# A change to a kernel

A Trainium2 kernel in raw Bass. Each change is traced through the code before it is run; then its result is given, and at the end why.

## The inputs

From the reference program:

~~~python
kernel_name = 'mk_macaron_d1_jaxref_r8_71a774'
~~~

The reference program's inputs, by name, type and shape:

~~~text
L0_attn_x: float32 [2, 2048, 256]
L0_attn_conv_w: float32 [3, 256, 192]
L0_attn_conv_b: float32 [192]
L0_attn_wq: float32 [64, 8, 64]
L0_attn_bq: float32 [8, 64]
L0_attn_wk: float32 [64, 8, 64]
L0_attn_bk: float32 [8, 64]
L0_attn_wv: float32 [64, 8, 64]
L0_attn_bv: float32 [8, 64]
L0_attn_wo: float32 [8, 64, 64]
L0_attn_bo: float32 [64]
L0_attn_proj_w: float32 [64, 256]
L0_attn_proj_b: float32 [256]
L0_ffn_gate_up_proj: float32 [8, 352, 256]
L0_ffn_down_proj: float32 [8, 256, 176]
L0_ffn_router_w: float32 [8, 256]
~~~

## The kernel

This version passes the check below. Parts that the changes do not touch are left out, as marked.

~~~python
from contextlib import ExitStack
import numpy as np
import concourse.bass as bass
from concourse import mybir
ALU = mybir.AluOpType
ACT = mybir.ActivationFunctionType
AX = mybir.AxisListType
F32 = mybir.dt.float32
F32R = mybir.dt.float32r
BF16 = mybir.dt.bfloat16
I32 = mybir.dt.int32
P = 128
BATCH, SEQ, D = 2, 2048, 256
TOKENS = BATCH * SEQ
TILES = TOKENS // P
DC = D // P
E, TOPK = 8, 2
H = 176
GU = 2 * H
HW = H // 2
HC = ((0, HW), (HW, HW))
EW = DC * GU + 2 * D
SLOT_TILES = (TOPK * TOKENS + E * (P - 1)) // P
SLOT_TILES += SLOT_TILES % 2
# ... lines 25 to 30 stand in the diff
GROUPS = TILES // GROUP
BATCHED = 4
EPS = 1e-5
# ... lines 34 to 53 stand in the diff
    with ctx:
        def sb(name, shape, dt=F32):
            return ctx.enter_context(nc.sbuf_tensor(name, shape, dt))
        def pb(name, banks):
            return ctx.enter_context(nc.psum_tensor(name, [P, 512 * banks], F32))
        def sem(name):
            return ctx.enter_context(nc.semaphore(name))
        x_sb = sb("x_sb", [P, TILES * D])
        h_ring = sb("h_ring", [P, GROUP, D])
# ... lines 63 to 75 stand in the diff
        ident_bf = sb("ident_bf", [P, P], BF16)
        before_bf = sb("before_bf", [P, P], BF16)
# ... lines 78 to 84 left out
        zeros = sb("zeros", [P, TILES * E])
        keep = sb("keep", [P, TILES])
        stats = sb("stats", [P, GROUP, 6])
        mv = sb("mv", [P, GROUP, 2])
# ... lines 89 to 106 stand in the diff
        eadj = sb("eadj", [P, E])
        slot = sb("slot", [P, TOPK, TILES])
# ... lines 109 to 152 stand in the diff
        F = pb("F", 1)
        SS = pb("SS", 2)
        G = pb("G", 1)
        loaded = sem("loaded")
        made = sem("made")
# ... lines 158 to 165 stand in the diff
        last = {n: sem(f"last_{n}") for n in "g0 g1 g2 g3 combined gate".split()}
        x_in = [sem(f"x_in{g}") for g in range(GROUPS)]
        R = [dict() for _ in range(2)]
        for L in range(2):
            for n in ("logits", "picked", "diff", "expd", "counted", "tiles", "lanes", "numbered", "tabled", "table", "gate_pool",
                      "staged", "g0", "g1", "g2", "g3", "rowsT", "rowsT_hi", "rowsT_lo", "gu", "silu",
                      "hid", "hidT", "hidT_hi", "hidT_lo",
# ... lines 173 to 186 stand in the diff
        out_rows = out.rearrange("b s d -> (b s) d").rearrange("(i p) d -> p i d", p=P)
        x_view = x_sb[:, :].rearrange("p (i d) -> p i d", d=D)
        w_view = w_lo[:, :].rearrange("p (e n) -> p e n", n=EW)
# ... lines 190 to 204 stand in the diff
            if not isinstance(n, int) or n > 0:
                eng.wait_ge(sem, n)
        FIRST_TURN, LOOP_FROM, LOOP_TO, LAST_TURN = -PRE - 1, 4, TILES - PRE - 1, TILES + POST
        def turns(eng, turn, chain=None, per=0):
            for i in range(FIRST_TURN, LOOP_FROM):
                turn(i, i % 2)
            with eng.Fori(0, (LOOP_TO - LOOP_FROM) // 2) as j:
                if chain:
                    chain.enter(j, per)
                for u in range(2):
                    turn(LOOP_FROM + 2 * j + u, u)
            if chain:
                chain.leave((LOOP_TO - LOOP_FROM) // 2)
            for i in range(LOOP_TO, LAST_TURN):
                turn(i, i % 2)
# ... lines 220 to 227 left out
                step(s, s, 0)
        def is_tile(s):
# ... lines 230 to 235 stand in the diff
        @block.sync
        def _(sp):
# ... lines 238 to 258 left out
            def store_y(L):
# ... lines 260 to 262 left out
                with sp.Fori(0, SLOT_TILES // RING) as j:
                    for u in range(RING):
                        sp.wait_ge(r["y_sb"], RING * j + u + 1 + 2)
                        sp.dma_start(y_dram[bass.ds((RING * j + u) * P, P), :], y_sb[:, u, :]
                                     ).then_inc(r[f"st{u}"], 16)
                for u in range(RING):
# ... lines 269 to 274 stand in the diff
            store_second()
            end_phase(sp, 3)
# ... lines 277 to 285 left out
        def _(pool):
            made_n = [0]
            def const_step(ins):
                ins.then_inc(made, 1)
                made_n[0] += 1
                pool.wait_ge(made, made_n[0])
# ... lines 292 to 304 left out
            const_step(pool.memset(zeros[:, :], 0.0))
            const_step(pool.memset(keep[:, :], 1.0))
# ... lines 307 to 319 stand in the diff
                    for p in range(2):
                        pool.wait_ge(r["tiles"], 2 * j + p + 1)
                        for k in range(TOPK):
                            ins = pool.tensor_tensor(
# ... lines 324 to 327 left out
            def gather_rows(L):
                r = R[L]
                half = 2 * RING
# ... lines 331 to 351 left out
                        pool.sem_inc(z["gate"], 1)
# ... lines 353 to 357 left out
            def attention():
                t = T
                def turn(i, u):
# ... lines 361 to 366 left out
                    if there(b):
# ... lines 368 to 370 left out
                        pool.wait_ge(t["stage"], b + 1)
                        pool.sem_inc(t["gate"], 1)
                        for k in range(TOPK):
                            pool.indirect_dma_start(
# ... lines 375 to 381 stand in the diff
            end_phase(pool, 1)
# ... lines 383 to 392 left out
        def _(a):
            def experts(r):
                a.sem_inc(r["rowsT_hi"], 2)
                a.sem_inc(r["hidT_hi"], 2)
                a.sem_inc(r["y_sb"], 2)
# ... lines 398 to 426 left out
            def attention():
                t = T
                def turn(i, u):
# ... lines 430 to 452 stand in the diff
                        after(a, t["logits"], b)
                        a.activation(hT_sb[:, 0, :], A[:, D:2 * D], ACT.Copy).then_inc(t["hrT_sb"], 1)
                    if there(i + 1):
# ... lines 456 to 458 left out
                        for h in range(NH):
                            e = a.activation(pr[:, q, h, :], SS[:, h * P:(h + 1) * P], ACT.Exp,
# ... lines 461 to 467 stand in the diff
                a.preload_act_table(ACT.Copy)
                with a.Fori(0, TILES // 2) as j:
                    for p in range(2):
                        a.wait_ge(first["transposed"], 2 * j + p + 1)
                        a.activation(hT_sb[:, p, :], (A, B)[p][:, 0:D], ACT.Copy).then_inc(first["copied"], 1)
            def difference(r):
                a.wait_ge(r["diff"], 1)
                a.activation(wtmp[:, 0, :], wtmp[:, 1, :], ACT.Exp).then_inc(r["expd"], 1)
# ... lines 476 to 482 stand in the diff
            experts(R[0])
# ... lines 484 to 491 left out
        def _(v):
            st = Steps(v, dve)
# ... lines 494 to 497 left out
            v.wait_ge(const, 3)
            v.tensor_scalar(erank[:, :], iota_f[:, 0:E], -float(E), None, ALU.add).then_inc(const, 1)
            v.tensor_scalar(number[:, :], iota_f[:, 0:TILES], float(P), part_f[:, 0:1], ALU.mult, ALU.add
# ... lines 501 to 519 stand in the diff
                    for u in range(GROUP):
                        st.did(v.bn_stats(stats[:, u, :], x_tile(GROUP * g + u)))
                    st.wait()
                    v.sem_inc(passed_dve, 1)
                    for u in range(GROUP):
                        st.did(v.bn_aggr(mv[:, u, :], stats[:, u, :]))
# ... lines 526 to 532 stand in the diff
                        if g:
                            v.wait_ge(first["transposed"], GROUP * (g - 1) + u + 1)
                        v.tensor_scalar(h_ring[:, u, :], x_tile(GROUP * g + u), mv[:, u, 0:1],
                                        rstd[:, u:u + 1], ALU.subtract, ALU.mult).then_inc(first["normed"], 1)
            def add_experts(z, t, q, rows_in):
                v.wait_ge(z[f"g{q}"], rows_in)
                for k in range(TOPK):
                    st.did(v.scalar_tensor_tensor(out=x_tile(t), in0=yg[:, q, k, :], scalar=wts[:, k, bass.ds(t, 1)],
                                                  in1=x_tile(t), op0=ALU.mult, op1=ALU.add))
                    st.wait()
                v.sem_inc(z["combined"], 1)
            def last_sum():
                v.sem_inc(last["combined"], PAIRS)
# ... lines 546 to 551 left out
            def route(L, from_psum):
# ... lines 553 to 603 left out
                with v.Fori(0, TILES // BATCHED // 2) as j:
                    for p in range(2):
                        v.wait_ge(r["tabled"], 2 * j + p + 1)
                        at = bass.ds((2 * j + p) * BATCHED, BATCHED)
                        for where, onehot, width, done in ((stile, tile_oh, SLOT_TILES, "tiles"),
                                                           (slane, lane_oh, P, "lanes")):
                            for k in range(TOPK):
                                ins = v.tensor_tensor(
# ... lines 612 to 628 left out
                v.sem_inc(r["hid"], 2)
                v.sem_inc(r["rowsT_lo"], 2)
                v.sem_inc(r["hidT_lo"], 2)
# ... lines 632 to 653 left out
            def attention():
                t = T
                def stats_of(b, col):
                    st.did(v.bn_stats(stats[:, col, :], x_tile(b)))
                    st.wait()
                    v.sem_inc(passed_dve, 1)
                    st.did(v.bn_aggr(mv4[:, col, :], stats[:, col, :]))
                def turn(i, u):
                    if there(i):
                        v.wait_ge(t["exp"], i + 1)
# ... lines 664 to 696 stand in the diff
                        st.did(v.tensor_reduce(nmax[:, q, :], SS[:, :].rearrange("p (h s) -> p h s", s=P), AX.X,
# ... lines 698 to 728 stand in the diff
                        v.tensor_copy(lg[:, bass.ds(b, 1), :].rearrange("p a e -> p (a e)"), G[:, P:P + E]
# ... lines 730 to 739 stand in the diff
            route(0, True)
# ... lines 741 to 751 left out
        def _(pe):
            held_regs = [pe.alloc_register(f"weights_held{u}") for u in range(2)]
            next_regs = [pe.alloc_register(f"weights_next{u}") for u in range(RING)]
            def weights_vo():
# ... lines 756 to 762 stand in the diff
                    pe.wait_ge(z["normed"], t + 1)
# ... lines 764 to 768 left out
                def logits(p, t):
# ... lines 770 to 801 left out
            def experts(r):
# ... lines 803 to 865 left out
                with pe.Fori(0, ROUNDS) as j:
                    at = [held(reg) for reg in held_regs + next_regs]
# ... lines 868 to 873 left out
                at = [held(reg) for reg in held_regs + next_regs]
                for u in range(2, 2 + RING):
                    s = RING * ROUNDS + u
# ... lines 877 to 914 stand in the diff
                            x = pe.transpose(CC[:, h * P:(h + 1) * P], pr[:, u, h, :], ident[:, :])
                        x.then_inc(t["prT"], 1)
# ... lines 917 to 923 stand in the diff
                        x.then_inc(t["xT"], 1)
                    if there(i - POST):
                        b, q = i - POST, (u + POST) % 2
# ... lines 927 to 969 stand in the diff
            pe.wait_ge(const, 5)
            first_router()
# ... lines 972 to 978 stand in the diff
            weights_vo()
            pe.wait_ge(const, 6)
# ... lines 981 to 986 left out
def kernel(**inputs):
# ... lines 988 to 990 left out
    from concourse.bass_utils import run_bass_kernel_spmd as _run
# ... lines 992 to 998 stand in the diff
        "wvT": _np.concatenate([a["L0_attn_wv"].transpose(2, 1, 0), a["L0_attn_bv"].T.reshape(KD, NH, 1)], 2),
# ... lines 1000 to 1021 left out
~~~

## The check

Each version is built for the chip and then run in the instruction-level simulator with its race detector on. The run must end, and the outputs must be finite and agree with the reference within bounds. A version can fail by a data race, a semaphore race, a deadlock, NaN or inf, wrong values, a read of memory that it has not written, or a refusal by the build. The simulator fills memory that was never written with NaN and refuses most reads of bytes that still belong to an earlier tile.

## Change 1, to the kernel above

~~~diff
--- before.py
+++ after.py
@@ -25,6 +25,9 @@
 TAPS, W = 3, 64
 NH, KD = 8, 64
 SCALE = float(KD) ** -0.5
+CW = TAPS * 3 * W + W
+V_AT = TAPS * 2 * W
+V_END = TAPS * 3 * W
 HEAD_AT = [4 * (h % 2) + h // 2 for h in range(NH)]
 PRE, POST = 5, 3
 GROUP = 8
@@ -34,20 +37,41 @@
 MAGIC = 12582912.0
 RSQRT_SEED = float(0x5F3759DF)
 MASKED = -1e9
+class Overlay:
+    def __init__(self, tensor):
+        self.tensor, self.at = tensor, 0
+    def take(self, rows, n, width):
+        first, self.at = self.at, self.at + n * width
+        return self.tensor[0:rows, first:self.at].rearrange("p (n w) -> p n w", w=width)
 class Steps:
-    def __init__(self, eng, sem):
-        self.eng, self.sem, self.n, self.loop = eng, sem, 0, 0
+    def __init__(self, eng, sem, gate=None):
+        self.eng, self.sem, self.gate, self.n, self.loop = eng, sem, gate, 0, 0
     def did(self, instruction):
         instruction.then_inc(self.sem, 1)
         self.n += 1
     def wait(self):
         self.eng.wait_ge(self.sem, self.loop + self.n)
+        if self.gate:
+            self.eng.sem_inc(self.gate, 1)
     def enter(self, var, per_round):
         self.n0, self.per_round = self.n, per_round
         self.loop = var * per_round
     def leave(self, rounds):
         assert self.n == self.n0 + self.per_round, (self.n - self.n0, self.per_round)
         self.n, self.loop = self.n0 + rounds * self.per_round, 0
+NEWTON = 1 + 3 * 4
+def newton(eng, st, va, g, t):
+    st.did(eng.tensor_scalar(g.bitcast(I32), va.bitcast(I32), -0.5, RSQRT_SEED, ALU.mult, ALU.add))
+    st.wait()
+    for _ in range(3):
+        st.did(eng.tensor_tensor(t, g, g, ALU.mult))
+        st.wait()
+        st.did(eng.tensor_tensor(t, t, va, ALU.mult))
+        st.wait()
+        st.did(eng.tensor_scalar(t, t, -0.5, 1.5, ALU.mult, ALU.add))
+        st.wait()
+        st.did(eng.tensor_tensor(g, g, t, ALU.mult))
+        st.wait()
 def macaron_kernel(nc, x, conv_w, conv_b, wq, wk, wvT, wo, bq, bk, bo, proj_w, proj_b, gupT, dpT, rwT,
                    out, h_dram, y_dram):
     ctx = ExitStack()
@@ -63,13 +87,15 @@
         w_lo = sb("w_lo", [P, E * EW])
         w_hi = sb("w_hi", [P, E * EW], F32R)
         rw_sb = sb("rw_sb", [P, DC * E])
-        conv_sb = sb("conv_sb", [P, TAPS * DC, 3 * W])
+        conv_lo = sb("conv_lo", [P, DC, CW], F32R)
+        conv_hi = sb("conv_hi", [P, DC, CW], F32R)
         convb_sb = sb("convb_sb", [P, 2])
-        wq_sb = sb("wq_sb", [W + 1, NH * KD])
-        wk_sb = sb("wk_sb", [W + 1, NH * KD])
+        wqk_lo = sb("wqk_lo", [W + 1, 2, NH * KD], F32R)
+        wqk_hi = sb("wqk_hi", [W + 1, 2, NH * KD], F32R)
         wvT_sb = sb("wvT_sb", [KD, NH, W + 1])
         wo_sb = sb("wo_sb", [KD, NH, W])
-        vo_sb = sb("vo_sb", [W + 1, NH * W])
+        wvo_hi = sb("wvo_hi", [W + 1, NH * W], F32R)
+        wvo_lo = sb("wvo_lo", [W + 1, NH * W], F32R)
         bo_sb = sb("bo_sb", [W, 1])
         proj_sb = sb("proj_sb", [W + 1, D])
         ident = sb("ident", [P, P])
@@ -89,18 +115,21 @@
         var = sb("var", [P, GROUP])
         rstd = sb("rstd", [P, GROUP])
         nt = sb("nt", [P, GROUP])
+        shared = sb("shared", [P, 2752])
+        shared_r = sb("shared_r", [P, 2048], F32R)
         hT_sb = sb("hT_sb", [P, 2, D])
         lg = sb("lg", [P, TILES, E])
-        lg2 = sb("lg2", [P, TILES, E])
-        tmp = sb("tmp", [P, TILES, E])
+        in_routing = Overlay(shared)
+        lg2 = in_routing.take(P, TILES, E)
+        tmp = in_routing.take(P, TILES, E)
         top = sb("top", [P, TOPK, TILES])
         pick = sb("pick", [P, TOPK, TILES])
         oh = sb("oh", [P, TOPK, TILES, E])
         sel_bf = sb("sel_bf", [P, TILES * E], BF16)
         wts = sb("wts", [P, TOPK, TILES])
         wtmp = sb("wtmp", [P, 2, TILES])
-        tot = sb("tot", [P, E, TILES])
-        cum = sb("cum", [P, E, TILES])
+        tot = in_routing.take(P, E, TILES)
+        cum = in_routing.take(P, E, TILES)
         ecnt = sb("ecnt", [P, E])
         etil = sb("etil", [P, E])
         etcum = sb("etcum", [P, E])
@@ -109,44 +138,54 @@
         stile = sb("stile", [P, TOPK, TILES])
         slane = sb("slane", [P, TOPK, TILES])
         slot_i = sb("slot_i", [P, TOPK, TILES], I32)
-        eidw = sb("eidw", [1, SLOT_TILES, E])
+        eidw = in_routing.take(1, SLOT_TILES, E)
         eidf = sb("eidf", [1, SLOT_TILES])
         at_i = sb("at_i", [1, SLOT_TILES + 2], I32)
         pr = sb("pr", [P, 2, NH, P])
         number = sb("number", [P, TILES])
         lane_oh = pr[:, :, :, :].rearrange("p b (k n) s -> p b k n s", k=TOPK)
-        tile_oh = h_ring[:, :, :].rearrange("p i d -> p (i d)")[:, 0:2 * TOPK * BATCHED * SLOT_TILES].rearrange(
-            "p (b k n s) -> p b k n s", b=2, k=TOPK, n=BATCHED)
+        tile_oh = in_routing.take(P, 2 * TOPK * BATCHED, SLOT_TILES).rearrange("p (b k n) s -> p b k n s", b=2, k=TOPK)
         tok_i = sb("tok_i", [P, SLOT_TILES], I32)
         RING = 4
         PAIRS = 4
         stage = sb("stage", [P, 2, RING], I32)
-        rows = sb("rows", [P, RING, D])
-        rowsT_hi = sb("rowsT_hi", [P, 2, D], F32R)
-        rowsT_lo = sb("rowsT_lo", [P, 2, D], F32R)
-        gate = sb("gate", [P, 2, H])
-        hid = sb("hid", [P, 2, H])
-        hidT_hi = sb("hidT_hi", [HW, 2, 2 * P], F32R)
-        hidT_lo = sb("hidT_lo", [HW, 2, 2 * P], F32R)
-        y_sb = sb("y_sb", [P, RING, D])
+        in_experts, in_experts_r = Overlay(shared), Overlay(shared_r)
+        rows = in_experts.take(P, RING, D)
+        rowsT_hi = in_experts_r.take(P, 2, D)
+        rowsT_lo = in_experts_r.take(P, 2, D)
+        gate = in_experts.take(P, 2, H)
+        hid = in_experts.take(P, 2, H)
+        hidT_hi = in_experts_r.take(HW, 2, 2 * P)
+        hidT_lo = in_experts_r.take(HW, 2, 2 * P)
+        y_sb = in_experts.take(P, RING, D)
         cstage = sb("cstage", [P, PAIRS, TOPK], I32)
         yg = sb("yg", [P, PAIRS, TOPK, D])
-        xT = sb("xT", [P, 2, DC, P + TAPS - 1])
-        qT = sb("qT", [W + 1, P])
-        kT = sb("kT", [W + 1, P])
-        vT = sb("vT", [W + 1, P])
-        qh = sb("qh", [P, 512])
-        kh = sb("kh", [P, 512])
-        vo = sb("vo", [P, 2, 512])
+        in_attention, in_attention_r = Overlay(shared), Overlay(shared_r)
+        qh_hi = in_attention_r.take(P, 1, 512)[:, 0, :]
+        qh_lo = in_attention_r.take(P, 1, 512)[:, 0, :]
+        kh_hi = in_attention_r.take(P, 1, 512)[:, 0, :]
+        kh_lo = in_attention_r.take(P, 1, 512)[:, 0, :]
+        vo = in_attention.take(P, 2, 512)
+        prT = in_attention.take(P, NH, P)
+        ha = in_attention.take(P, 2, D)
+        xT_hi = sb("xT_hi", [P, 2, DC, P + TAPS - 1], F32R)
+        xT_lo = sb("xT_lo", [P, 2, DC, P + TAPS - 1], F32R)
+        vtap = sb("vtap", [W, P])
+        qkv = sb("qkv", [W, 3, P])
+        qkv_hi = sb("qkv_hi", [W + 1, 3, P], F32R)
+        qkv_lo = sb("qkv_lo", [W + 1, 3, P], F32R)
         nmax = sb("nmax", [P, 2, NH])
         psums = sb("psums", [P, 2, NH])
         prec = sb("prec", [P, 2, NH])
-        prT = sb("prT", [P, NH, P])
-        mha = sb("mha", [P, W])
         mhaT = sb("mhaT", [W + 1, P])
-        ha = sb("ha", [P, 2, D])
         hr = sb("hr", [P, 2, D])
         mv4 = sb("mv4", [P, 4, 2])
+        var4 = sb("var4", [P, 4])
+        nt4 = sb("nt4", [P, 4])
+        rstd4 = sb("rstd4", [P, 4])
+        shift4 = sb("shift4", [P, 4])
+        conv_in = yg[:, :, :, :].rearrange("p n k d -> p (n k d)")[:, 0:DC * V_END].rearrange("p (c n) -> p c n", c=DC)
+        wqk_in = h_ring[0:W + 1, :, :].rearrange("p i d -> p (i d)")[:, 0:2 * NH * KD].rearrange("p (a n) -> p a n", a=2)
         A = pb("A", 1)
         B = pb("B", 1)
         CC = pb("CC", 2)
@@ -158,8 +197,9 @@
         const = sem("const")
         phase = sem("phase")
         dve = sem("dve")
-        act = sem("act")
+        pool_steps = sem("pool_steps")
         wprep = sem("wprep")
+        late = sem("late")
         high = sem("high")
         low = sem("low")
         first = {n: sem(f"first_{n}") for n in "normed transposed copied stored".split()}
@@ -173,14 +213,15 @@
                       "y", "y_sb", "st0", "st1", "st2", "st3"):
                 R[L][n] = sem(f"r{L}_{n}")
         T = {n: sem(f"a_{n}") for n in (
-            "g0", "g1", "gate", "stage", "combined", "normed", "xT", "hrT", "xT_sb", "hrT_sb", "halo", "qk", "v",
-            "qkv_sb", "qh", "kh", "vh", "qh_sb", "kh_sb", "vo_sb", "scores", "max", "exp", "rec", "norm", "prT",
-            "prT_a", "prT_d", "mha", "mha_sb", "mhaT", "mhaT_sb", "out", "logits", "res", "lg", "routed", "stored0", "stored1")}
+            "g0", "g1", "gate", "stage", "combined", "moments", "rstd", "normed", "xT", "hrT", "xT_hi", "xT_lo",
+            "hrT_sb", "halo", "conv", "qkv", "qkv_hi", "qkv_lo", "qh", "kh", "vh", "qh_hi", "kh_hi", "heads", "vo",
+            "scores", "max", "exp", "rec", "norm", "prT", "prT_even", "prT_odd", "mha", "mhaT", "out", "logits", "res",
+            "lg", "routed", "stored0", "stored1")}
         written = sem("written")
         rw_in = sem("rw_in")
         final = sem("final")
         passed_dve = sem("passed_dve")
-        passed_pe = sem("passed_pe")
+        passed_pool = sem("passed_pool")
         ENGINES = 5
         block = ctx.enter_context(nc.Block())
         x_rows = x.rearrange("b s d -> (b s) d").rearrange("(i p) d -> p i d", p=P)
@@ -190,15 +231,20 @@
         loads = [(w_view[:, :, 0:DC * GU], gupT)]
         loads += [(w_view[0:HW, :, DC * GU + c * D:DC * GU + (c + 1) * D], dpT[o:o + w, :, :])
                   for c, (o, w) in enumerate(HC)]
-        loads += [(conv_sb[:, :, :], conv_w), (convb_sb[:, 0:1], conv_b[0:2 * W, :]),
-                  (convb_sb[0:W, 1:2], conv_b[2 * W:3 * W, :]), (wq_sb[0:W, :], wq), (wq_sb[W:W + 1, :], bq),
-                  (wk_sb[0:W, :], wk), (wk_sb[W:W + 1, :], bk), (wvT_sb[:, :, :], wvT),
+        loads += [(conv_in, conv_w), (convb_sb[:, 0:1], conv_b[0:2 * W, :]),
+                  (convb_sb[W:2 * W, 1:2], conv_b[2 * W:3 * W, :]), (wvT_sb[:, :, :], wvT),
                   (wo_sb[:, :, :], wo), (bo_sb[:, :], bo), (proj_sb[0:W, :], proj_w), (proj_sb[W:W + 1, :], proj_b)]
-        N_CONST = 10 + BATCH + 4
+        late_loads = [(wqk_in[0:W, 0, :], wq), (wqk_in[W:W + 1, 0, :], bq), (wqk_in[0:W, 1, :], wk),
+                      (wqk_in[W:W + 1, 1, :], bk)]
+        N_CONST = 10 + BATCH + 4 + 1 + 2 * DC
         def weight_parts():
             for e in range(E):
                 for rows_of, cols in ((P, slice(e * EW, e * EW + DC * GU)), (HW, slice(e * EW + DC * GU, (e + 1) * EW))):
-                    yield w_lo[0:rows_of, cols], w_hi[0:rows_of, cols]
+                    yield w_lo[0:rows_of, cols], w_hi[0:rows_of, cols], w_lo[0:rows_of, cols].bitcast(F32R)
+            for c in range(DC):
+                yield conv_in[:, c, :], conv_hi[:, c, 0:V_END], conv_lo[:, c, 0:V_END]
+            for n in range(2):
+                yield wqk_in[:, n, :], wqk_hi[:, n, :], wqk_lo[:, n, :]
         def x_tile(t):
             return x_sb[:, bass.ds(t * D, D)]
         def after(eng, sem, n):
@@ -230,6 +276,8 @@
             return not isinstance(s, int) or 0 <= s < SLOT_TILES
         def there(b):
             return not isinstance(b, int) or 0 <= b < TILES
+        def upto(n):
+            return min(n, TILES) if isinstance(n, int) else n
         def end_phase(eng, k):
             eng.drain().then_inc(phase, 1)
             eng.wait_ge(phase, ENGINES * (k + 1))
@@ -269,6 +317,8 @@
                     sp.wait_ge(r[f"st{u}"], 16 * (SLOT_TILES // RING + 1))
             store_first()
             end_phase(sp, 0)
+            for dst, src in late_loads:
+                sp.dma_start(dst, src).then_inc(late, 16)
             end_phase(sp, 1)
             store_y(0)
             end_phase(sp, 2)
@@ -307,13 +357,19 @@
             for b in range(1, BATCH + 1):
                 edge = b * TILES // BATCH - 1
                 const_step(pool.memset(keep[:, edge:edge + 1], 0.0))
-            for t in (qT, kT, vT, mhaT):
-                const_step(pool.memset(t[W:W + 1, :], 1.0))
+            const_step(pool.memset(mhaT[W:W + 1, :], 1.0))
+            const_step(pool.memset(qkv[:, :, :], 1.0))
+            const_step(pool.tensor_copy(qkv_hi[W:W + 1, :, :], qkv[0:1, :, :]))
+            const_step(pool.memset(qkv[:, :, :], 0.0))
+            const_step(pool.tensor_copy(qkv_lo[W:W + 1, :, :], qkv[0:1, :, :]))
+            for c in range(DC):
+                for part in (conv_hi, conv_lo):
+                    const_step(pool.tensor_copy(part[:, c, V_END:], zeros[:, 0:W]))
             assert made_n[0] == N_CONST
             def low_parts():
-                for n, (whole, hi) in enumerate(weight_parts()):
+                for n, (whole, hi, lo) in enumerate(weight_parts()):
                     pool.wait_ge(high, n + 1)
-                    pool.tensor_tensor(whole.bitcast(F32R), whole, hi.bitcast(F32), ALU.subtract).then_inc(low, 1)
+                    pool.tensor_tensor(lo, whole, hi.bitcast(F32), ALU.subtract).then_inc(low, 1)
             def numbers(L):
                 r = R[L]
                 with pool.Fori(0, TILES // BATCHED // 2) as j:
@@ -375,7 +431,21 @@
                                 out=yg[:, q, k, :], out_offset=None, in_=y_dram[:, :],
                                 in_offset=bass.IndirectOffsetOnAxis(ap=cstage[:, q, k:k + 1], axis=0)
                             ).then_inc(t[f"g{q}"], 16)
-                turns(pool, turn)
+                    if u == 1:
+                        pool.wait_ge(t["moments"], i - FIRST_TURN + 1)
+                        after(pool, t["normed"], upto(i + 4))
+                        after(pool, t["routed"], upto(i - 2))
+                        pool.sem_inc(passed_pool, 1)
+                        steps.did(pool.tensor_scalar(var4[:, :], mv4[:, :, 1], EPS, None, ALU.add))
+                        steps.wait()
+                        newton(pool, steps, var4[:, :], rstd4[:, :], nt4[:, :])
+                        steps.did(pool.tensor_tensor(shift4[:, :], mv4[:, :, 0], rstd4[:, :], ALU.mult))
+                        steps.wait()
+                        steps.did(pool.tensor_scalar(shift4[:, :], shift4[:, :], -1.0, None, ALU.mult))
+                        steps.wait()
+                        pool.sem_inc(t["rstd"], 2)
+                steps = Steps(pool, pool_steps, passed_pool)
+                turns(pool, turn, steps, 3 + NEWTON)
             end_phase(pool, 0)
             low_parts()
             numbers(0)
@@ -430,23 +500,45 @@
                     if there(i + 1):
                         b, q = i + 1, (u + 1) % 2
                         a.wait_ge(t["qh"], b + 1)
-                        a.activation(qh[:, :], CC[:, 0:512], ACT.Copy, scale=SCALE).then_inc(t["qh_sb"], 1)
+                        a.activation(qh_hi, CC[:, 0:512], ACT.Copy, scale=SCALE).then_inc(t["qh_hi"], 1)
+                        a.wait_ge(t["kh"], b + 1)
+                        a.activation(kh_hi, CC[:, 512:1024], ACT.Copy).then_inc(t["kh_hi"], 1)
                         a.wait_ge(t["vh"], b + 1)
-                        a.activation(vo[:, q, :], F[:, :], ACT.Copy).then_inc(t["vo_sb"], 1)
+                        a.activation(vo[:, q, :], F[:, :], ACT.Copy).then_inc(t["vo"], 1)
+                    if u == 0 and (there(i + 4) or there(i - POST) or there(i - POST + 1)):
+                        a.wait_ge(t["rstd"], i - FIRST_TURN)
+                        for b, dst, done, col in ((i + 3, ha, t["normed"], 0), (i - POST, hr, t["routed"], 2)):
+                            for k in range(2):
+                                if not there(b + k):
+                                    continue
+                                if col == 0:
+                                    after(a, t["xT"], b + k - 1)
+                                    place = 1 - k
+                                else:
+                                    after(a, t["hrT"], b + k - 1)
+                                    after(a, t[f"stored{k}"], 8 * (b - 1 if k == 0 else b + 1))
+                                    place = k
+                                a.activation(dst[:, place, :], x_tile(b + k), ACT.Identity,
+                                             bias=shift4[:, col + k:col + k + 1],
+                                             scale=rstd4[:, col + k:col + k + 1]).then_inc(done, 1)
+                    if there(i + 2):
+                        a.wait_ge(t["qkv"], i + 3)
+                        a.activation(qkv_hi[0:W, :, :], qkv[:, :, :], ACT.Copy).then_inc(t["qkv_hi"], 1)
                     if there(i):
                         a.wait_ge(t["prT"], i + 1)
-                        a.activation(prT[:, 0:4, :], CC[:, 0:512].rearrange("p (h n) -> p h n", h=4),
-                                     ACT.Copy).then_inc(t["prT_a"], 1)
+                        for half, done in enumerate(("prT_even", "prT_odd")):
+                            a.activation(prT[:, 4 * half:4 * half + 4, :],
+                                         CC[:, 512 * half:512 * (half + 1)].rearrange("p (h n) -> p h n", h=4),
+                                         ACT.Copy).then_inc(t[done], 1)
                     if there(i + 3):
                         b, q = i + 3, (u + 3) % 2
                         a.wait_ge(t["xT"], b + 1)
                         if there(i - POST):
                             a.wait_ge(t["hrT"], i - POST + 1)
-                        after(a, t["qk"], b - 1)
-                        after(a, t["v"], b - 1)
+                        after(a, t["conv"], b - 1)
                         after(a, t["halo"], b - 1)
-                        a.activation(xT[:, q, :, TAPS - 1:], A[:, 0:D].rearrange("p (c n) -> p c n", c=DC),
-                                     ACT.Copy).then_inc(t["xT_sb"], 1)
+                        a.activation(xT_hi[:, q, :, TAPS - 1:], A[:, 0:D].rearrange("p (c n) -> p c n", c=DC),
+                                     ACT.Copy).then_inc(t["xT_hi"], 1)
                     if there(i - POST):
                         b = i - POST
                         a.wait_ge(t["hrT"], b + 1)
@@ -461,7 +553,7 @@
                                              bias=nmax[:, q, h:h + 1], accum_out=psums[:, q, h:h + 1])
                         e.then_inc(t["exp"], 1)
                 a.wait_ge(wprep, 1)
-                a.activation(vo_sb[:, :], A[0:W + 1, :], ACT.Copy).then_inc(wprep, 1)
+                a.activation(wvo_hi[:, :], A[0:W + 1, :], ACT.Copy).then_inc(wprep, 1)
                 a.preload_act_table(ACT.Exp)
                 turns(a, turn)
             def first_copies():
@@ -476,7 +568,9 @@
             a.sem_inc(first["copied"], 2)
             first_copies()
             end_phase(a, 0)
-            for whole, hi in weight_parts():
+            for n, (whole, hi, _) in enumerate(weight_parts()):
+                if n == 2 * E + DC:
+                    a.wait_ge(late, 16 * len(late_loads))
                 a.activation(hi, whole, ACT.Copy).then_inc(high, 1)
             difference(R[0])
             end_phase(a, 1)
@@ -501,19 +595,6 @@
                             ).then_inc(const, 1)
             v.wait_ge(const, 5)
             v.memset(at_i[:, :], 0)
-            def newton(cols):
-                va, g, t = var[:, 0:cols], rstd[:, 0:cols], nt[:, 0:cols]
-                st.did(v.tensor_scalar(t.bitcast(I32), va.bitcast(I32), 1, None, ALU.logical_shift_right))
-                st.wait()
-                st.did(v.tensor_scalar(g.bitcast(I32), t.bitcast(I32), -1.0, RSQRT_SEED, ALU.mult, ALU.add))
-                st.wait()
-                for _ in range(3):
-                    st.did(v.tensor_tensor(t, g, g, ALU.mult))
-                    st.wait()
-                    st.did(v.scalar_tensor_tensor(out=t, in0=t, scalar=-0.5, in1=va, op0=ALU.mult, op1=ALU.mult))
-                    st.wait()
-                    st.did(v.scalar_tensor_tensor(out=g, in0=t, scalar=1.5, in1=g, op0=ALU.add, op1=ALU.mult))
-                    st.wait()
             def first_norm():
                 for g in range(GROUPS):
                     v.wait_ge(x_in[g], 16)
@@ -526,7 +607,7 @@
                     st.wait()
                     st.did(v.tensor_scalar(var[:, :], mv[:, :, 1], EPS, None, ALU.add))
                     st.wait()
-                    newton(GROUP)
+                    newton(v, st, var[:, :], rstd[:, :], nt[:, :])
                     if g:
                         v.wait_ge(first["stored"], 16 * g)
                     for u in range(GROUP):
@@ -664,33 +745,37 @@
                         v.reciprocal(prec[:, u, :], psums[:, u, :]).then_inc(t["rec"], 1)
                     if there(i + 2):
                         b, q = i + 2, u
-                        v.wait_ge(t["xT_sb"], b + 1)
-                        after(v, t["qk"], b)
-                        after(v, t["v"], b)
-                        v.tensor_scalar(xT[:, 1 - q, :, 0:TAPS - 1], xT[:, q, :, P:P + TAPS - 1],
-                                        keep[:, bass.ds(b, 1)], None, ALU.mult).then_inc(t["halo"], 1)
+                        v.wait_ge(t["xT_lo"], b + 1)
+                        after(v, t["conv"], b)
+                        for part in (xT_hi, xT_lo):
+                            halo = v.tensor_scalar(part[:, 1 - q, :, 0:TAPS - 1], part[:, q, :, P:P + TAPS - 1].bitcast(F32),
+                                                   keep[:, bass.ds(b, 1)], None, ALU.mult)
+                        halo.then_inc(t["halo"], 1)
                     if there(i + 1):
-                        v.wait_ge(t["kh"], i + 2)
-                        v.tensor_copy(kh[:, :], CC[:, 512:1024]).then_inc(t["kh_sb"], 1)
-                    if u == 0 and (there(i + 4) or there(i - POST) or there(i - POST + 1)):
+                        v.wait_ge(t["qh_hi"], i + 2)
+                        v.scalar_tensor_tensor(out=qh_lo, in0=CC[:, 0:512], scalar=SCALE, in1=qh_hi.bitcast(F32),
+                                               op0=ALU.mult, op1=ALU.subtract)
+                        v.wait_ge(t["kh_hi"], i + 2)
+                        v.tensor_tensor(kh_lo, CC[:, 512:1024], kh_hi.bitcast(F32), ALU.subtract
+                                        ).then_inc(t["heads"], 1)
+                    if there(i + PRE):
+                        b, q = i + PRE, (u + PRE) % 2
+                        add_experts(t, b, q, 8 * TOPK * (b - q + 2))
+                        if u == 0:
+                            after(v, t["rstd"], i - FIRST_TURN)
+                            v.sem_inc(passed_dve, 1)
+                        stats_of(b, u)
+                    if there(i + 2):
+                        v.wait_ge(t["conv"], i + 3)
+                        after(v, t["qkv_hi"], i + 2)
+                        v.tensor_scalar(qkv[:, 0, :], B[0:W, 0:P], convb_sb[0:W, 0:1], None, ALU.add)
+                        v.tensor_scalar(qkv[:, 1, :], B[W:2 * W, 0:P], convb_sb[W:2 * W, 0:1], None, ALU.add)
+                        st.did(v.tensor_scalar(vtap[:, :], B[W:2 * W, P + 1:2 * P + 1], convb_sb[W:2 * W, 1:2], None,
+                                               ALU.add))
                         st.wait()
-                        st.did(v.tensor_scalar(var[:, 0:4], mv4[:, :, 1], EPS, None, ALU.add))
+                        st.did(v.tensor_tensor(qkv[:, 2, :], B[0:W, P:2 * P], vtap[:, :], ALU.add))
                         st.wait()
-                        newton(4)
-                        for b, dst, done, col in ((i + 3, ha, t["normed"], 0), (i - POST, hr, t["routed"], 2)):
-                            for k in range(2):
-                                if not there(b + k):
-                                    continue
-                                if col == 0:
-                                    after(v, t["xT"], b + k - 1)
-                                    place = 1 - k
-                                else:
-                                    after(v, t["hrT"], b + k - 1)
-                                    after(v, t[f"stored{k}"], 8 * (b - 1 if k == 0 else b + 1))
-                                    place = k
-                                v.tensor_scalar(dst[:, place, :], x_tile(b + k), mv4[:, col + k, 0:1],
-                                                rstd[:, col + k:col + k + 1], ALU.subtract, ALU.mult
-                                                ).then_inc(done, 1)
+                        v.sem_inc(t["qkv"], 1)
                     if there(i + 1):
                         q = (u + 1) % 2
                         v.wait_ge(t["scores"], i + 2)
@@ -698,31 +783,30 @@
                                                ALU.max))
                         st.wait()
                         v.tensor_scalar(nmax[:, q, :], nmax[:, q, :], -1.0, None, ALU.mult).then_inc(t["max"], 1)
-                    if there(i):
-                        v.wait_ge(t["prT"], i + 1)
-                        v.tensor_copy(prT[:, 4:8, :], CC[:, 512:1024].rearrange("p (h n) -> p h n", h=4)
-                                      ).then_inc(t["prT_d"], 1)
-                    if there(i - 1):
-                        v.wait_ge(t["mhaT"], i)
-                        v.tensor_scalar(mhaT[0:W, :], G[0:W, 0:P], bo_sb[:, 0:1], None, ALU.add
-                                        ).then_inc(t["mhaT_sb"], 1)
-                    if there(i + PRE):
-                        b, q = i + PRE, (u + PRE) % 2
-                        add_experts(t, b, q, 8 * TOPK * (b - q + 2))
-                        stats_of(b, u)
                     if there(i + 2):
-                        v.wait_ge(t["v"], i + 3)
-                        v.tensor_scalar(qT[0:W, :], B[0:W, 0:P], convb_sb[0:W, 0:1], None, ALU.add)
-                        v.tensor_scalar(kT[0:W, :], B[W:2 * W, 0:P], convb_sb[W:2 * W, 0:1], None, ALU.add)
-                        v.tensor_scalar(vT[0:W, :], B[0:W, P:2 * P], convb_sb[0:W, 1:2], None, ALU.add
-                                        ).then_inc(t["qkv_sb"], 1)
+                        v.wait_ge(t["qkv_hi"], i + 3)
+                        v.tensor_tensor(qkv_lo[0:W, :, :], qkv[:, :, :], qkv_hi[0:W, :, :].bitcast(F32), ALU.subtract
+                                        ).then_inc(t["qkv_lo"], 1)
+                    if there(i + 3):
+                        b, q = i + 3, (u + 3) % 2
+                        v.wait_ge(t["xT_hi"], b + 1)
+                        v.tensor_tensor(xT_lo[:, q, :, TAPS - 1:], A[:, 0:D].rearrange("p (c n) -> p c n", c=DC),
+                                        xT_hi[:, q, :, TAPS - 1:].bitcast(F32), ALU.subtract).then_inc(t["xT_lo"], 1)
                     if there(i - 1):
                         b = i - 1
                         v.wait_ge(t["out"], b + 1)
+                        if there(i - POST):
+                            v.wait_ge(t["logits"], i - POST + 1)
                         st.did(v.tensor_tensor(x_tile(b), x_tile(b), G[:, D:2 * D], ALU.add))
                         st.wait()
                         v.sem_inc(t["res"], 1)
+                        if u == 0:
+                            after(v, t["rstd"], i - FIRST_TURN)
+                            v.sem_inc(passed_dve, 1)
                         stats_of(b, 2 + u)
+                    if u == 1:
+                        st.wait()
+                        v.sem_inc(t["moments"], 2)
                     if there(i - POST):
                         b = i - POST
                         v.wait_ge(t["logits"], b + 1)
@@ -730,10 +814,17 @@
                                       ).then_inc(t["lg"], 1)
                     if there(i):
                         v.wait_ge(t["mha"], i + 1)
-                        v.tensor_copy(mha[:, :], F[:, 0:W]).then_inc(t["mha_sb"], 1)
+                        v.tensor_scalar(mhaT[0:W, :], F[0:W, 0:P], bo_sb[:, 0:1], None, ALU.add
+                                        ).then_inc(t["mhaT"], 1)
+                v.wait_ge(wprep, 2)
+                v.tensor_tensor(wvo_lo[:, :], A[0:W + 1, :], wvo_hi[:, :].bitcast(F32), ALU.subtract).then_inc(wprep, 1)
                 st.did(v.memset(mv4[:, :, :], 1.0))
-                v.memset(xT[:, 0, :, 0:TAPS - 1], 0.0).then_inc(const, 1)
-                turns(v, turn, st, 12 + 2 * (1 + TOPK + 2 + 3))
+                for part in (xT_hi, xT_lo):
+                    lead = v.tensor_scalar(part[:, 0, :, 0:TAPS - 1],
+                                           zeros[:, 0:DC * (TAPS - 1)].rearrange("p (c n) -> p c n", c=DC),
+                                           1.0, None, ALU.mult)
+                lead.then_inc(const, 1)
+                turns(v, turn, st, 2 * (TOPK + 2 + 2 + 1 + 3))
             first_norm()
             end_phase(v, 0)
             v.wait_ge(loaded, 16 * len(loads))
@@ -756,7 +847,7 @@
                 for h in range(NH):
                     i = pe.matmul(A[0:W + 1, h * W:(h + 1) * W], wvT_sb[:, h, :], wo_sb[:, h, :], start=True, stop=True)
                 i.then_inc(wprep, 1)
-                pe.wait_ge(wprep, 2)
+                pe.wait_ge(wprep, 3)
             def first_router():
                 z = first
                 def turn(u, t):
@@ -877,38 +968,59 @@
                     step(s, s, 0, at[u], at[u - 2])
             def attention():
                 t = T
+                def split(dst, stationary, moving, start, stop, **kw):
+                    for n, (s, m) in enumerate(((0, 0), (0, 1), (1, 0))):
+                        x = pe.matmul(dst, stationary[s], moving[m], start=start and n == 0, stop=stop and n == 2, **kw)
+                    return x
                 def turn(i, u):
                     if there(i + 1):
                         b, q = i + 1, (u + 1) % 2
-                        pe.wait_ge(t["qkv_sb"], b + 1)
-                        after(pe, t["prT_a"], i)
-                        after(pe, t["prT_d"], i)
-                        for o, wgt, src, done in ((0, wq_sb, qT, "qh"), (512, wk_sb, kT, "kh")):
+                        pe.wait_ge(t["qkv_lo"], b + 1)
+                        after(pe, t["prT_odd"], i)
+                        for n, done in enumerate(("qh", "kh")):
                             for m in range(4):
-                                x = pe.matmul(CC[:, o + m * P:o + (m + 1) * P], wgt[:, m * P:(m + 1) * P], src[:, :],
-                                              start=True, stop=True)
+                                cols = slice(m * P, (m + 1) * P)
+                                x = split(CC[:, 512 * n + m * P:512 * n + (m + 1) * P],
+                                          (wqk_hi[:, n, cols], wqk_lo[:, n, cols]),
+                                          (qkv_hi[:, n, :], qkv_lo[:, n, :]), True, True)
                             x.then_inc(t[done], 1)
-                        after(pe, t["mha_sb"], i)
-                        after(pe, t["vo_sb"], b)
-                        pe.matmul(F[:, :], vT[:, :], vo_sb[:, :], start=True, stop=True).then_inc(t["vh"], 1)
-                        pe.wait_ge(t["qh_sb"], b + 1)
-                        pe.wait_ge(t["kh_sb"], b + 1)
+                        after(pe, t["mhaT"], i)
+                        after(pe, t["vo"], b)
+                        split(F[:, :], (qkv_hi[:, 2, :], qkv_lo[:, 2, :]), (wvo_hi[:, :], wvo_lo[:, :]), True, True
+                              ).then_inc(t["vh"], 1)
+                    if there(i + 2):
+                        b, q = i + 2, u
+                        pe.wait_ge(t["xT_lo"], b + 1)
+                        after(pe, t["halo"], b)
+                        after(pe, t["qkv"], b)
+                        for c in range(DC):
+                            for k in range(TAPS):
+                                split(B[:, 0:P], (conv_hi[:, c, k * P:(k + 1) * P],
+                                                  conv_lo[:, c, k * P:(k + 1) * P]),
+                                      (xT_hi[:, q, c, k:k + P], xT_lo[:, q, c, k:k + P]),
+                                      c == 0 and k == 0, c == DC - 1 and k == TAPS - 1)
+                        for c in range(DC):
+                            split(B[:, P:2 * P + TAPS - 1], (conv_hi[:, c, V_AT:V_AT + P],
+                                                             conv_lo[:, c, V_AT:V_AT + P]),
+                                  (xT_hi[:, q, c, :], xT_lo[:, q, c, :]), c == 0, False, skip_group_check=True)
+                        for c in range(DC):
+                            x = split(B[:, P:2 * P], (conv_hi[:, c, V_AT + P:], conv_lo[:, c, V_AT + P:]),
+                                      (xT_hi[:, q, c, TAPS - 1:], xT_lo[:, q, c, TAPS - 1:]), False, c == DC - 1,
+                                      skip_group_check=True)
+                        x.then_inc(t["conv"], 1)
+                    if there(i + 1):
+                        b = i + 1
+                        pe.wait_ge(t["heads"], b + 1)
                         after(pe, t["exp"], b)
                         for m in range(2):
                             pe.matmul(SS[:, 512 * m:512 * (m + 1)], ident_bf[:, :], mask_bf[:, :], start=True,
                                       stop=False, skip_group_check=True)
                         for h in range(NH):
                             lo, at, m = KD * (h % 2), HEAD_AT[h], h // 2
-                            x = pe.matmul(SS[:, at * P:(at + 1) * P], qh[lo:lo + KD, m * P:(m + 1) * P],
-                                          kh[lo:lo + KD, m * P:(m + 1) * P], start=False, stop=(m == 3),
-                                          skip_group_check=True)
+                            part = (slice(lo, lo + KD), slice(m * P, (m + 1) * P))
+                            x = split(SS[:, at * P:(at + 1) * P], (qh_hi[part], qh_lo[part]), (kh_hi[part], kh_lo[part]),
+                                      False, m == 3, skip_group_check=True)
                         x.then_inc(t["scores"], 1)
-                    if there(i - 1):
-                        pe.wait_ge(t["mha_sb"], i)
-                        after(pe, t["res"], i - 1)
-                        after(pe, t["lg"], i - POST)
-                        pe.sem_inc(passed_pe, 1)
-                        pe.transpose(G[0:W, 0:P], mha[:, :], ident[:, :]).then_inc(t["mhaT"], 1)
                     if there(i):
                         pe.wait_ge(t["norm"], i + 1)
                         for h in range(NH):
@@ -917,7 +1029,7 @@
                     if there(i + 3):
                         b, q = i + 3, (u + 1) % 2
                         pe.wait_ge(t["normed"], b + 1)
-                        after(pe, t["xT_sb"], b)
+                        after(pe, t["xT_lo"], b)
                         after(pe, t["hrT_sb"], i - POST)
                         for c in range(DC):
                             x = pe.transpose(A[:, c * P:(c + 1) * P], ha[:, q, c * P:(c + 1) * P], ident[:, :])
@@ -927,43 +1039,29 @@
                         pe.wait_ge(t["routed"], b + 1)
                         after(pe, t["hrT_sb"], b)
                         if not there(i + 3):
-                            pe.wait_ge(t["xT_sb"], TILES)
+                            pe.wait_ge(t["xT_lo"], TILES)
                         for c in range(DC):
                             x = pe.transpose(A[:, D + c * P:D + (c + 1) * P], hr[:, u, c * P:(c + 1) * P],
                                              ident[:, :])
                         x.then_inc(t["hrT"], 1)
-                    if there(i + 2):
-                        b, q = i + 2, u
-                        pe.wait_ge(t["xT_sb"], b + 1)
-                        after(pe, t["halo"], b)
-                        after(pe, t["qkv_sb"], b)
-                        for o, w, dst, done in ((0, 2 * W, B[:, 0:P], "qk"), (2 * W, W, B[0:W, P:2 * P], "v")):
-                            for c in range(DC):
-                                for k in range(TAPS):
-                                    x = pe.matmul(dst, conv_sb[:, k * DC + c, o:o + w], xT[:, q, c, k:k + P],
-                                                  start=(c == 0 and k == 0), stop=(c == DC - 1 and k == TAPS - 1))
-                            x.then_inc(t[done], 1)
+                    after(pe, t["res"], upto(i - 1))
+                    after(pe, t["lg"], i - POST)
                     if there(i - 1):
-                        pe.wait_ge(t["mhaT_sb"], i)
+                        pe.wait_ge(t["mhaT"], i)
+                        pe.matmul(G[:, D:2 * D], mhaT[:, :], proj_sb[:, :], start=True, stop=True
+                                  ).then_inc(t["out"], 1)
                     if there(i - POST):
-                        if not there(i - 1):
-                            pe.wait_ge(t["res"], TILES)
                         pe.wait_ge(t["hrT_sb"], i - POST + 1)
-                        after(pe, t["lg"], i - POST)
                         for c in range(DC):
                             x = pe.matmul(G[:, P:P + E], hT_sb[:, 0, c * P:(c + 1) * P], rw_sb[:, c * E:(c + 1) * E],
                                           start=(c == 0), stop=(c == DC - 1))
                         x.then_inc(t["logits"], 1)
-                    if there(i - 1):
-                        pe.matmul(G[:, D:2 * D], mhaT[:, :], proj_sb[:, :], start=True, stop=True
-                                  ).then_inc(t["out"], 1)
                     if there(i):
-                        pe.wait_ge(t["prT_a"], i + 1)
-                        pe.wait_ge(t["prT_d"], i + 1)
-                        pe.wait_ge(t["vo_sb"], i + 2 if there(i + 1) else i + 1)
-                        for h in range(NH):
-                            x = pe.matmul(F[:, 0:W], prT[:, HEAD_AT[h], :], vo[:, u, h * W:(h + 1) * W],
-                                          start=(h == 0), stop=(h == NH - 1))
+                        pe.wait_ge(t["vo"], i + 2 if there(i + 1) else i + 1)
+                        for n, h in enumerate(list(range(0, NH, 2)) + list(range(1, NH, 2))):
+                            pe.wait_ge(t["prT_even" if n < 4 else "prT_odd"], i + 1)
+                            x = pe.matmul(F[0:W, 0:P], vo[:, u, h * W:(h + 1) * W], prT[:, HEAD_AT[h], :],
+                                          start=(n == 0), stop=(n == NH - 1))
                         x.then_inc(t["mha"], 1)
                 turns(pe, turn)
             pe.wait_ge(rw_in, 16)
@@ -972,7 +1070,7 @@
             pe.wait_ge(loaded, 16 * len(loads))
             end_phase(pe, 0)
             route(0)
-            pe.wait_ge(low, 2 * E)
+            pe.wait_ge(low, 2 * E + DC + 2)
             end_phase(pe, 1)
             experts(R[0])
             end_phase(pe, 2)
@@ -992,7 +1090,8 @@
     a = {n: _np.asarray(v) for n, v in inputs.items()}
     f32 = {
         "x": a["L0_attn_x"],
-        "conv_w": a["L0_attn_conv_w"].reshape(TAPS, DC, P, 3 * W).transpose(2, 0, 1, 3).reshape(P, TAPS * DC, 3 * W),
+        "conv_w": _np.concatenate([part.reshape(TAPS, DC, P, -1).transpose(2, 1, 0, 3).reshape(P, DC, -1) for part in
+                                   (a["L0_attn_conv_w"][:, :, 0:2 * W], a["L0_attn_conv_w"][:, :, 2 * W:])], 2),
         "conv_b": a["L0_attn_conv_b"].reshape(3 * W, 1),
         "wq": a["L0_attn_wq"].reshape(W, NH * KD),
         "wk": a["L0_attn_wk"].reshape(W, NH * KD),
~~~

### Trace

**Step 1. Hunks in order.**
- Helpers: `CW`=640, `V_AT`=384, `V_END`=576; `Overlay`; `Steps` gains `gate`; `newton` becomes shared, 1+12 steps.
- SBUF: `conv_hi/lo`, `wqk_hi/lo`, `wvo_hi/lo`, `shared`, `shared_r`. Routing, expert and attention buffers become overlays. `conv_in` lies in `yg`, `wqk_in` in `h_ring`.
- Semaphores: `pool_steps`, `late`, `passed_pool`, a new `T` list.
- Loads: `late_loads` after phase 0; `N_CONST` grows; `weight_parts` yields triples.
- Pool: constants, low parts, rsqrt in attention.
- ACT: hi copies of q, k, xT and qkv, both prT halves, and normalisation.
- DVE: lo parts, `vtap`, moments, direct `mhaT`, `wvo_lo`.
- PE: `split` products, packed v convolution, transposed head output.
- Host: `conv_w` layout.

**Step 2. Do the overlays fit?** SLOT_TILES = 9208//128 = 71, rounded up to 72. Routing: 4·256 + 576 + 16·72 = 2752. Experts: 1024+352+352+1024 = 2752. Attention: 1024+1024+512 = 2560. `shared_r`: 4·512 = 2048 in both uses. `conv_in` takes 1152 of 2048 columns and `wqk_in` 1024 of 2048. About 40 KB per partition of separate buffers goes and less comes in, so space is not at risk.

**Step 3. Do overlay lifetimes meet?** Routing ends at `end_phase(…, 1)`, experts at 2, and `store_y` waits for its stores before phase 2. Attention ends at phase 3. `yg` is first gathered into during attention, after `low_parts` finished before phase 1. `h_ring` is rewritten by `late_loads` only after `end_phase(sp, 0)`, and `tile_oh` has left it. ACT waits `late` for 64 at part 18, the first wqk part. The call of `route` for the second layer is in omitted lines.

**Step 4. Constants and counts.** Pool makes 1 + 4 + 2·DC = 9 steps where 4 stood; `N_CONST` grows by 1+4 to match. Parts: 16+2+2 = 20, and PE waits `2 * E + DC + 2` = 20. `conv_hi/lo` columns 576 to 639 come from `zeros`, and row W of `qkv_hi/lo` from Pool copies, so every F32R byte read has a writer.

**Step 5. Chain lengths.** DVE per turn: experts 2, `stats_of` 2, `vtap` and v sum 2, `nmax` 1, residual 1, `stats_of` 2, which is 10; the argument gives 2·10. Pool per pair: 1+13+2 = 16 = `3 + NEWTON`. The assertion in `leave` holds.

**Step 6. Is the rsqrt handoff ordered?** i=-5: DVE puts tile 0 in column 1, then `moments`=2; Pool waits 2 and sets `rstd`=2. i=-4: ACT waits 2 and writes tile 0 to `ha` place 0, `normed`=1. i=-3: PE waits 1 and reads q=0. Pool at i=-3 waits `normed` ≥ 1 before overwriting `rstd4`.

Middle, i=5: Pool waits `normed` 9 and `routed` 3; ACT at i=4 made tiles 7 and 8 (count 9) and tiles 1 and 2 (count 3). Last, i=33: `moments` 40, `normed` 32, `routed` 31, the last supplied by ACT at i=32 with tiles 29 and 30. DVE overwrites `mv4` at u=0 only behind `after(v, t["rstd"], i - FIRST_TURN)`. Unfilled columns hold 1.0 from the memset. Ordered at both ends.

**Step 7. Does a turn deadlock?** PE makes qh, kh and vh from turn i-1's `qkv_lo`, then conv from turn i-1's `xT_lo`, and only then waits `heads`. ACT gives `qh_hi`, `kh_hi`; DVE gives `heads`, then needs conv, already issued. DVE waits `scores`; PE needed `heads` and the previous `exp`. DVE waits `qkv_hi`; ACT reaches it after `rstd` of Pool turn i-1. DVE waits `xT_hi`; ACT first needs prT (from `norm`, from `rec`, early in DVE) and hrT, which PE issues without any DVE result from later in the turn. Then `out`, `logits`, `res`, `moments`. Pool's norm and gather code is partly omitted, but its new wait comes after them. No cycle appears.

**Step 8. Are reused operands safe?** `qkv_hi` for tile i+2 is written after ACT's wait on `vh` for tile i+1, PE's last reader. `qkv` is rewritten after `qkv_hi` ≥ i+2. `qh_hi` is rewritten after the next `qh`, which PE completes behind the earlier scores. `xT_hi` waits conv and halo ≥ i+2. `xT_lo` follows a conv wait in the same turn. `mhaT` is rewritten after `mha`, which PE issues behind `out`. None is left open.

**Step 9. Is the packed convolution right?** Taps 0 and 1 fill rows 0–63 and 64–127 over 130 columns; tap 2 plus zeros adds to columns P to 2P. `vtap` reads rows 64–127 at P+1, so tap 1 is aligned. Only c=0's first product of the second group has `start=True`. It clears bits of the bank but not data in columns 0 to P, as the Trainium skill's PSUM page says of `first_mm`. Host order gives 3·128 then 3·64 columns. Each DVE instruction has one PSUM input.

**Step 10. Numbers.** `qh_lo` is CC·SCALE minus `qh_hi`, and SCALE is 0.125. The seed now uses -0.5 times the integer bits in fp32; rounding by tens of units is far below the seed's error, and three Newton rounds follow. `shift4` is minus mean times rstd, so Identity gives the normalised row. F becomes vo^T·prT, [64,128], with bias `bo_sb` per row. Both heads and prT use `HEAD_AT`.

**Step 11. PSUM banks.** CC: ACT takes bank 1 while DVE takes bank 0, each behind its own semaphore, and PE's prT writes wait `heads`. G: DVE waits `logits` before reading `out`, and PE waits `res` and `lg`. A: ACT waits hrT before `xT_hi`, and PE waits `xT_lo` and `hrT_sb` before writing.

One pair remains in A. After `xT_hi`, ACT waits `hrT` and `after(a, t["logits"], b)`, both already met, and reads `A[:, D:2 * D]` while DVE reads `A[:, 0:D]` for `xT_lo`. Nothing orders these reads. The PSUM page says read against read in one bank and quadrant collides on silicon. They are reads of disjoint columns with no writer, so no value depends on their order; whether the check's detector counts them is not shown.

**Step 12. Weighing.** No count, lifetime or value fault was found. The only open item is the pair of reads of bank A, which would give B if read pairs are counted. Otherwise the riskiest new access is ACT's use of `rstd4` against Pool's rewrite, closed by `after(pool, t["normed"], upto(i + 4))` and its `routed` twin. The forecast is a pass, with B as the main alternative.

Verdict before the run: it passes the check (chance of passing: 64 in 100).

### Result

The version failed with a data race.

~~~text
PsumBankConflict: PSUM bank conflict (core 0): DVE READ(A) and the earlier Activation READ(A) both use PSUM bank 0, partitions 0-31, and nothing orders them: the earlier instruction is Activation instruction #419 and engine DVE is only synchronized with Activation instructions through #418.
Prior Instruction I-1755 : ACT Activation wait:S[a_hrT]>=1 out=[dt.float32@hT_sb_set:[[512, 128], [1, 256]]] in=[dt.float32@A_set+256:[[512, 128], [1, 256]], 0, 1, 0] func=ActivationFunctionType.Copy  update:S[a_hrT_sb]++1
Current Instruction I-2996 : DVE TensorTensor wait:S[a_xT_hi]>=7 out=[dt.float32r@xT_lo_set+2:[[520, 128], [130, 2], [1, 128]]] in=[dt.float32@A_set:[[512, 128], [1, 256]], dt.float32@xT_hi_set+2:[[520, 128], [130, 2], [1, 128]]] op=AluOpType.subtract  update:S[a_xT_lo]++1
~~~

## Trying a fix

Step 11 found this pair: #419 (I-1755, `hrT_sb`) and I-2996 (`xT_lo`, after `xT_hi` ≥ 7) meet at i=3, and read pairs count. The repair must order ACT behind `xT_lo`; where i+3 is no tile, PE's `xT_lo` wait already does.

~~~diff
--- before.py
+++ after.py
@@ -544,4 +544,6 @@
                         a.wait_ge(t["hrT"], b + 1)
                         after(a, t["logits"], b)
+                        if there(i + 3):
+                            a.wait_ge(t["xT_lo"], i + 4)
                         a.activation(hT_sb[:, 0, :], A[:, D:2 * D], ACT.Copy).then_inc(t["hrT_sb"], 1)
                     if there(i + 1):
~~~

ACT now reads the upper half of A only after DVE has read the lower half, and the next `xT_lo` follows through `xT_hi`. Count i + 4 covers tile i+3. The new risk is a deadlock, but before `xT_lo` DVE needs only `qh_hi`, `kh_hi`, `qkv_hi` and `xT_hi` from ACT's same turn, all earlier. The other banks show no such printed pair; a fault hidden in the loop or tail remains possible. Chance of passing: 82 in 100.

The patched version passed the check.

The check reported no further fault; the patched version was not run on a chip. The wait orders the two real reads of `A`, so it cures the fault and leaves the change whole. It gives up that overlap, and ACT's `exp` work behind the copy now also follows DVE's `xT_lo`. Ordering ACT behind `xT_lo` is not the only possible repair, as the try's "must" says: with the `hT_sb` copy and its waits placed ahead of the `xT_hi` copy, DVE's read would follow both through `xT_hi`. That was not tested.

## Why change 1 failed

The deciding rule is on the Trainium skill's PSUM page: two engines may not use one bank and quadrant at once, reads included, even at disjoint columns. Before the change ACT made both reads of `A` in a turn of attention, so its own queue kept them apart.

A chip's results can be harmed where the reads overlap: the page measured `PSUM_COLLISION` and wrong data. This kernel on a chip: not run.

The trace in hindsight. Step 11 found the exact pair and wrote "Nothing orders these reads". It then set the pair aside with "They are reads of disjoint columns with no writer, so no value depends on their order". That is false: the same PSUM page says colliding readers mostly get wrong data, at disjoint columns too. The page's rule covers reads against reads, so the doubt about whether read pairs count should have been settled towards a data race.

Step 12 repeated the error by treating the pair as an open detector question. Apart from that pair it named the `rstd4` rewrite as the riskiest access; that one is closed, as it says, and the `A` pair was not until the patched version.

The recounts in steps 4, 5 and 6 agree with the code. Step 2's "About 40 KB" does not: by the printed shapes, 54,560 bytes per partition of separate buffers go and 51,072 come in. Less does come in, as it says.

To carry over. When a change gives a second engine an access to a PSUM bank, list every access that other engines make to the same bank and 32-partition quadrant. See that each such pair is ordered, even where both sides only read disjoint columns.
